# A change to a kernel

A Trainium2 kernel in Tile. Each change is traced through the code before it is run; then its result is given, and at the end why.

## The inputs

From the reference program:

~~~python
kernel_name = 'mk_adj_preln_d4_adj_64_f64ac3'
~~~

The reference program's inputs, by name, type and shape:

~~~text
x: float32 [16, 1024, 64]
adj: float32 [16, 1024, 1024]
nodemask: bool [16, 1024]
L0_gnn_W1: float32 [64, 64]
L0_gnn_b1: float32 [64]
L0_gnn_W2: float32 [64, 64]
L0_gnn_b2: float32 [64]
L0_gnn_W_ih: float32 [192, 64]
L0_gnn_b_ih: float32 [192]
L0_gnn_W_hh: float32 [192, 64]
L0_gnn_b_hh: float32 [192]
L1_gnn_kernel: float32 [64, 64]
L2_gnn_W1: float32 [64, 128]
L2_gnn_b1: float32 [128]
L2_gnn_W2: float32 [128, 64]
L2_gnn_b2: float32 [64]
~~~

## The kernel

This version passes the check below. Parts that the changes do not touch are left out, as marked.

~~~python
from contextlib import ExitStack
import concourse.bass as bass
import concourse.tile as tile
from concourse import mybir
from concourse.bass import ds
from concourse.masks import make_identity
from concourse._compat import with_exitstack
F32 = mybir.dt.float32
F16 = mybir.dt.float16
BF16 = mybir.dt.bfloat16
I32 = mybir.dt.int32
U8 = mybir.dt.uint8
AF = mybir.ActivationFunctionType
ALU = mybir.AluOpType
AX = mybir.AxisListType
P = 128
EPS = 1e-5
# ... lines 18 to 24 stand in the diff
    (4, 4, 112, 128),
    (8, 24, 52, 64),
    (32, 32, 28, 32),
    (64, 32, 21, 32),
    (96, 32, 16, 16),
)
NFLAT = sum(r // 2 * k for _, r, k, _ in HEAVY)
NSLOT = sum(r // 2 * s for _, r, _, s in HEAVY)
NCOL = NFLAT // P
LIGHT = (((1,), 16), ((2, 3), 10), ((4, 5, 6, 7), 8))
ROUNDS = {1: 2, 2: 2, 3: 1, 4: 1, 5: 1, 6: 1, 7: 1}
OFFS = {}
for _ts, _k in LIGHT:
    for _t in _ts:
# ... lines 39 to 45 stand in the diff
        n *= 2
    layers, p = [], 1
    while p < n:
        k = p
        while k >= 1:
            layer = []
            for j in range(k % p, n - k, 2 * k):
                for i in range(min(k, n - j - k)):
                    if (i + j) // (2 * p) == (i + j + k) // (2 * p) and i + j + k < n_keys:
                        layer.append((i + j, i + j + k))
            if layer:
                layers.append(sorted(layer))
# ... lines 58 to 60 left out
def strided_runs(idx):
    runs, out = [], []
    for i in idx:
        if runs and sum(runs[-1]) == i:
            runs[-1][1] += 1
        else:
            runs.append([i, 1])
    while runs:
        s, ln = runs[0]
        best = [0]
        for b in range(1, len(runs)):
            if runs[b][1] == ln:
# ... lines 73 to 75 left out
                for c in mem[1:]:
                    if runs[c][0] == s + st * len(keep):
                        keep.append(c)
                if len(keep) > len(best):
                    best = keep
        st = runs[best[1]][0] - s if len(best) > 1 else 0
        out.append((s, st, len(best), ln))
        runs = [r for c, r in enumerate(runs) if c not in best]
    return out
def in_two_buffers(n_keys):
    at, plan = [0] * n_keys, []
    for layer in odd_even_layers(n_keys):
        groups = {}
        for i, j in layer:
            groups.setdefault((at[i], at[j], j - i), []).append(i)
        ops = []
        for (bi, bj, d), lows in sorted(groups.items()):
            for s, st, nr, ln in strided_runs(lows):
                ops.append((bi, bj, s, s + d, st, nr, ln))
        for i, j in layer:
            at[i] ^= 1
            at[j] ^= 1
        plan.append(ops)
# ... lines 99 to 109 stand in the diff
            if not ready:
                later = [s[2] for s in self.stages if s[2] > self.now]
                self.now = min(later)
                continue
            s = ready[0]
            s[3] = None
            try:
                y = next(s[1])
            except StopIteration:
                self.done.add(s[0])
# ... lines 120 to 123 left out
            elif isinstance(y, str):
                self.done.add(y)
            else:
                s[2] = self.now + y
class Clocked:
    def __init__(self, engine, order):
        self.engine, self.order = engine, order
    def __getattr__(self, name):
        f = getattr(self.engine, name)
        def call(*args, **kw):
# ... lines 134 to 142 left out
            self.order.now += (cols + 151) / 960
# ... lines 144 to 146 left out
def kernel_body(
    ctx: ExitStack,
    tc: tile.TileContext,
    x: bass.AP,
    adj: bass.AP,
    nodemask: bass.AP,
    g_W1: bass.AP,
    g_b1: bass.AP,
    g_W2: bass.AP,
    g_b2: bass.AP,
    W_ihT: bass.AP,
    b_ih: bass.AP,
    W_hhT: bass.AP,
    b_hh: bass.AP,
    kern: bass.AP,
    q_W1: bass.AP,
    q_b1: bass.AP,
    q_W2: bass.AP,
    q_b2: bass.AP,
    out: bass.AP,
):
    nc = tc.nc
    B, N, H = x.shape
    NT = N // P
# ... lines 171 to 177 stand in the diff
    make_identity(nc, ident)
    ident16 = const.tile([P, P], BF16, name="ident16")
    nc.vector.tensor_copy(ident16, ident)
    identh = const.tile([P, P], F16, name="identh")
    nc.vector.tensor_copy(identh, ident)
    offdiag = const.tile([P, P], BF16, name="offdiag")
    nc.vector.tensor_scalar(offdiag, ident, -1.0, 1.0, ALU.mult, ALU.add)
    offdiagh = const.tile([P, P], F16, name="offdiagh")
    nc.vector.tensor_scalar(offdiagh, ident, -1.0, 1.0, ALU.mult, ALU.add)
    onesh = const.tile([P, N], F16, name="onesh")
# ... lines 188 to 226 left out
    flag_i = const.tile([1, B + 1], I32, name="flag_i")
    def over_h(v):
        return v[:, :, None].to_broadcast([P, NT, H])
    def lists_for_all():
        lc = main.enter_context(tc.tile_pool(name="lc", bufs=1))
        st = main.enter_context(tc.tile_pool(name="st", bufs=3))
        ap_ = main.enter_context(tc.tile_pool(name="ap", bufs=1))
        wp = main.enter_context(tc.tile_pool(name="wp", bufs=1))
        qp = main.enter_context(tc.tile_pool(name="qp", bufs=1))
        ps1 = main.enter_context(tc.tile_pool(name="ps1", bufs=4, space=bass.MemoryType.PSUM))
        ps2 = main.enter_context(tc.tile_pool(name="ps2", bufs=2, space=bass.MemoryType.PSUM))
        def bank(dtype=F32):
            return ps1.tile([P, 512 * 4 // mybir.dt.size(dtype)], dtype, name="bank", tag="bank")
        def bank2():
            return ps2.tile([P, N], F32, name="bank2", tag="bank2")
        iota1 = lc.tile([P, N], F16, name="iota1")
        nc.gpsimd.iota(iota1, [[1, N]], base=1, channel_multiplier=0, allow_small_or_imprecise_dtypes=True)
        nid = lc.tile([P, NT], F32, name="nid")
        nc.gpsimd.iota(nid, [[P, NT]], base=0, channel_multiplier=1, allow_small_or_imprecise_dtypes=True)
        rev = lc.tile([P, NT], F32, name="rev")
        nc.vector.tensor_scalar(rev, nid, -1.0, float(N - 1), ALU.mult, ALU.add)
        sel = lc.tile([2 * NT, N], F16, name="sel")
        sel1 = wp.tile([2 * NT, N], F32, name="sel1", tag="am", bufs=2)
        selc = lc.tile([2 * NT, 1], F32, name="selc")
        nc.gpsimd.iota(selc, [[1, 1]], base=0, channel_multiplier=1, allow_small_or_imprecise_dtypes=True)
        nc.gpsimd.iota(
            sel1.rearrange("k (t p) -> k t p", p=P), [[1, NT], [0, P]], base=0, channel_multiplier=0,
            allow_small_or_imprecise_dtypes=True,
        )
        sel2 = wp.tile([2 * NT, N], F32, name="sel2", tag="am", bufs=2)
        nc.vector.tensor_scalar(sel2, sel1, float(NT), selc[:, 0:1], ALU.add, ALU.is_equal)
        nc.vector.tensor_scalar(sel1, sel1, selc[:, 0:1], float(N), ALU.is_equal, ALU.mult)
        nc.vector.tensor_add(sel, sel1, sel2)
        pad = lc.tile([P, 96], F32, name="pad")
# ... lines 261 to 269 stand in the diff
            o = OFFS[ts[0]]
            nc.gpsimd.iota(
                kid[:, o : o + k * len(ts)].rearrange("p (a k) -> p a k", k=k), [[0, len(ts)], [1, k]],
                base=0, channel_multiplier=0, allow_small_or_imprecise_dtypes=True,
            )
        nc.gpsimd.iota(kid[:, NLIGHT:NW], [[1, 256]], base=0, channel_multiplier=0, allow_small_or_imprecise_dtypes=True)
        wts = lc.tile([P, 3], F32, name="wts")
        for i in range(3):
            nc.vector.memset(wts[:, i : i + 1], QWEIGHTS[i])
        cap = lc.tile([P, NT], F32, name="cap")
        nc.vector.memset(cap, 0.0)
        for r0, nr, k, _ in HEAVY:
            if nr >= 32:
                nc.vector.memset(cap[r0 : r0 + nr, 0:1], float(k - 1))
        capr = lc.tile([32, 1], F32, name="capr")
        nc.gpsimd.iota(capr, [[1, 1]], base=0, channel_multiplier=1, allow_small_or_imprecise_dtypes=True)
# ... lines 286 to 292 stand in the diff
        nc.vector.memset(endm[32:64, SEG_B : SEG_B + 1], 1.0)
        nc.vector.memset(endm[64:128, SEG_C - 1 : SEG_C], 1.0)
        order = Order()
        V = Clocked(nc.vector, order)
# ... lines 297 to 304 stand in the diff
                "wd": dram.tile([2, NSLOT], BF16, name=f"wd{i}"),
                "tab": dram.tile([N + 1, H], F32, name=f"tab{i}"),
                "agg": dram.tile([N, H], F32, name=f"agg{i}"),
# ... lines 308 to 316 stand in the diff
            for r in range(n):
                V.max(dst[0:parts, 8 * r : 8 * r + 8], vals[0:parts])
                yield 0
                if r < n - 1:
                    V.match_replace(
                        scratch[0:parts], dst[0:parts, 8 * r : 8 * r + 8], vals[0:parts], 0.0
                    )
                    vals = scratch
        def prep(b, S):
            d = D[b % 3]
            S["X"] = X = st.tile([P, NT, H], F32, name="X")
            nc.sync.dma_start(X, x[b].rearrange("(t p) h -> p t h", p=P))
            nm8 = ap_.tile([P, NT], U8, name="nm8", bufs=2)
            nc.sync.dma_start(nm8, nodemask[b])
            S["nm"] = nm = st.tile([P, NT], F32, name="nm")
            V.tensor_copy(nm, nm8)
# ... lines 333 to 339 stand in the diff
                yield 4.0 if t == 0 else 2.0
                pt = bank2()
                for m in range(NT):
                    nc.tensor.transpose(pt[:, m * P : (m + 1) * P], a[:, m * P : (m + 1) * P], ident)
                nc.scalar.copy(adjT[:, :, t * P : (t + 1) * P], pt.rearrange("p (m n) -> p m n", n=P))
                nb = ap_.tile([P, N], F16, name="nb", bufs=2)
# ... lines 346 to 352 stand in the diff
                nc.scalar.activation(junk, a, AF.Copy, accum_out=rs[:, t : t + 1])
            yield 5.0
# ... lines 355 to 364 stand in the diff
            V.tensor_copy(dr[:, 0:NT], deg)
            V.tensor_copy(dr[:, NT : 2 * NT], rev)
            pdr = bank(F16)
            nc.tensor.transpose(pdr[0 : 2 * NT, 0:P], dr, identh)
            yield 1.0
            drT = ap_.tile([2 * NT, P], F16, name="drT", bufs=2)
            V.tensor_copy(drT, pdr[0 : 2 * NT, 0:P])
            yield 0.5
            kb = bank2()
# ... lines 374 to 377 left out
            sg = ap_.tile([P, NT], F32, name="sg", bufs=2)
            for t in range(NT):
                junk = ap_.tile([P, N], BF16, name="junk", bufs=2)
                nc.scalar.activation(
                    junk, kb, AF.Sign, bias=nkey[:, t : t + 1], accum_out=sg[:, t : t + 1]
                )
# ... lines 384 to 405 stand in the diff
            r12 = ap_.tile([P, 2, 2], F32, name="r12", bufs=2)
            V.tensor_copy(r12[:, 0, :], half_i)
            dil = ap_.tile([P, 2], F32, name="dil", bufs=2)
            V.scalar_tensor_tensor(dil, inf[:, :, 1], T_THRESH, inf[:, :, 2], ALU.is_gt, ALU.mult)
            V.tensor_mul(r12[:, 0, :], r12[:, 0, :], dil)
            V.tensor_scalar(r12[:, 1, :], r12[:, 0, :], 2.0, None, ALU.mult)
            cut = ap_.tile([P, 2, 2], F32, name="cut", bufs=2)
# ... lines 413 to 448 stand in the diff
                        nc.gpsimd.indirect_dma_start(
                            out=d["kd"].rearrange("n (w o) -> (n w) o", o=1),
# ... lines 451 to 480 stand in the diff
                nc.scalar.copy(
                    k0p.rearrange("p (s j) -> p s j", s=8), k0d[0:32, :].rearrange("p (j s) -> p s j", s=8)
                )
                nc.sync.dma_start(d["seg"][:, :], k0p)
                sg2 = ap_.tile([P, 2, P], F16, name="sg2", bufs=2)
                nc.sync.dma_start(sg2, d["seg"].rearrange("(g r) (s j) -> (r s) g j", g=2, s=8))
                LH = ap_.tile([P, 32], F16, name="LH", bufs=2)
                yield from rounds(4, LH, k0d, mr)
                LA = ap_.tile([P, 32], F16, name="LA", bufs=2)
                mra = ap_.tile([P, P], F16, name="mra", bufs=2)
                yield from rounds(4, LA, sg2[:, 0, :], mra)
                LB = ap_.tile([P, SEG_C], F16, name="LB", bufs=2)
                mra = ap_.tile([P, P], F16, name="mra", bufs=2)
                yield from rounds(2, LB, sg2[:, 1, :], mra)
                nc.sync.dma_start(d["cl"][0:8, :].rearrange("r (s k) -> (r s) k", s=8), LA[64:128, 0:SEG_C])
                nc.sync.dma_start(d["cl"][8:24, :].rearrange("r (s k) -> (r s) k", s=8), LB)
                cl = ap_.tile([24, 8 * SEG_C], F16, name="cl", bufs=2)
                nc.sync.dma_start(cl, d["cl"][:, :])
                yield 7.0
                LC = ap_.tile([24, 56], F16, name="LC", bufs=2)
                mrc = ap_.tile([24, 8 * SEG_C], F16, name="mrc", bufs=2)
                yield from rounds(7, LC, cl, mrc, 24)
                fe = ap_.tile([P, 32], F16, name="fe", bufs=2)
# ... lines 504 to 506 left out
                base = 0
                for ci, (r0, nr, k, _) in enumerate(HEAVY):
                    o = d["idx"][:, base : base + nr // 2 * k].rearrange("h (a k) -> a h k", k=k)
# ... lines 510 to 520 left out
                    base += nr // 2 * k
            for ts, k in LIGHT:
                o = OFFS[ts[0]]
                V.tensor_copy(
                    L[:, o : o + k * len(ts)].rearrange("p (a k) -> p a k", k=k)[:, :, 0],
                    info[:, ts[0] : ts[-1] + 1, 0],
                )
            V.tensor_tensor(fl[:, 0:NT], info[:, :, 1], cap, ALU.is_gt)
            V.reduce_max(flags[:, b : b + 1], fl, AX.X)
            S["idxL"] = idxL = st.tile([P, NLIGHT], I32, name="idxL")
            V.tensor_copy(idxL, L[:, 0:NLIGHT])
            ih = ap_.tile([2 * NCOL, P], F16, name="ih", bufs=2)
            nc.sync.dma_start(ih, d["idx"].rearrange("h (c p) -> (h c) p", p=P))
            yield 6.0
            pih = bank(F16)
            nc.tensor.transpose(pih[:, 0 : 2 * NCOL], ih, identh[0 : 2 * NCOL, 0 : 2 * NCOL])
            yield 1.0
            S["idxH"] = idxH = st.tile([P, 2, NCOL], I32, name="idxH")
            V.tensor_copy(idxH.rearrange("p h c -> p (h c)"), pih[:, 0 : 2 * NCOL])
            nz = ap_.tile([P, NLIGHT], F32, name="nz", bufs=1)
            V.tensor_scalar(nz, L[:, 0:NLIGHT], 0.0, None, ALU.is_gt)
            mm = ap_.tile([P, NT], F32, name="mm", bufs=2)
            mx = ap_.tile([P, NW], F32, name="mx", tag="rank")
            for ts, k in LIGHT:
                o, n = OFFS[ts[0]], len(ts)
                g = mm[:, ts[0] : ts[-1] + 1]
                V.reduce_sum(g, nz[:, o : o + k * n].rearrange("p (a k) -> p a k", k=k), AX.X)
                V.tensor_copy(
                    mx[:, o : o + k * n].rearrange("p (a k) -> p a k", k=k), g[:, :, None].to_broadcast([P, n, k])
                )
            V.tensor_copy(mx[:, NLIGHT:NW], m0.to_broadcast([P, 256]))
            V.tensor_scalar(mx, mx, -1.0, None, ALU.add)
            u = ap_.tile([P, 3, NW], F32, name="u", tag="ks2")
            for i in range(3):
                V.scalar_tensor_tensor(u[:, i, :], mx, -TAUS[i], kid, ALU.mult, ALU.add)
# ... lines 556 to 564 left out
            base = 0
            for r0, nr, _, s in HEAVY:
                nc.sync.dma_start(
                    d["wd"][:, base : base + nr // 2 * s].rearrange("h (a k) -> a h k", k=s),
                    w[r0 : r0 + nr, NLIGHT : NLIGHT + s],
                )
                base += nr // 2 * s
            yield 5.0
        def layernorm_relu(X, h=None):
            s = wp.tile([P, NT], F32, name="ln_s", bufs=2)
            V.reduce_sum(s, X, AX.X)
            V.tensor_scalar(s, s, -1.0 / H, None, ALU.mult)
# ... lines 577 to 587 left out
            V.scalar_tensor_tensor(h, xc, 0.0, over_h(v), ALU.max, ALU.mult)
# ... lines 589 to 591 left out
        def transposed(h, dst):
            pt = bank2()
            for t in range(NT):
                nc.tensor.transpose(pt[0:H, t * P : (t + 1) * P], h[:, t, :], ident)
            nc.scalar.copy(dst, pt[0:H, :])
        def back(srcT):
            pa = bank()
            for t in range(NT):
                nc.tensor.transpose(pa[:, t * H : (t + 1) * H], srcT[:, t * P : (t + 1) * P], ident[0:H, 0:H])
            return pa.rearrange("p (t h) -> p t h", h=H)
        def dense01(b, S):
            X, adjT, rs = S["X"], S["adjT"], S["rs"]
            h = yield from layernorm_relu(X)
# ... lines 605 to 608 left out
            pm = bank2()
            for i in range(NH):
                sl = slice(i * 512, (i + 1) * 512)
                nc.tensor.matmul(pm[0:H, sl], w1, cat[0:H, sl], start=True, stop=True)
            nc.scalar.activation(m1T[0:H], pm[0:H, :], AF.Relu, bias=b1)
            yield 5.0
            p2 = bank()
# ... lines 616 to 622 left out
            pm = bank2()
            for i in range(NH):
                sl = slice(i * 512, (i + 1) * 512)
                for m in range(NT):
                    nc.tensor.matmul(
                        pm[0:H, sl], m2[:, m, :], adjT[:, m, sl], start=(m == 0), stop=(m == NT - 1)
                    )
            yield 12.0
            nc.scalar.activation(cat[H:P, :], pm[0:H, :], AF.Relu)
# ... lines 632 to 634 left out
            for g in range(2):
                pg = bank2()
# ... lines 637 to 642 left out
                gs = slice(4 * g, 4 * g + 4)
# ... lines 644 to 655 left out
            h = yield from layernorm_relu(X)
# ... lines 657 to 663 left out
            V.scalar_tensor_tensor(dinv, rs, 0.0, dinv, ALU.is_gt, ALU.mult)
            pk = bank()
# ... lines 666 to 672 left out
            pm = bank2()
            for i in range(NH):
                sl = slice(i * 512, (i + 1) * 512)
                for m in range(NT):
                    nc.tensor.matmul(
                        pm[0:H, sl], tr[:, m, :], adjT[:, m, sl], start=(m == 0), stop=(m == NT - 1)
# ... lines 679 to 681 left out
            nc.scalar.copy(g1[0:H], pm[0:H, :])
# ... lines 683 to 689 left out
            V.scalar_tensor_tensor(X, u1, 0.0, X, ALU.max, ALU.add)
            S["h2"] = yield from layernorm_relu(X, st.tile([P, NT, H], F32, name="h2"))
            yield 0
            nc.sync.dma_start(D[b % 3]["tab"][1 : N + 1, :].rearrange("(t p) h -> p t h", p=P), S["h2"])
            yield 3.5
        def gather(b, dst, idx):
            nc.gpsimd.indirect_dma_start(
# ... lines 697 to 702 stand in the diff
            S["hb"] = hb = [qp.tile([P, NSLOT], F32, name="hb0"), None]
            S["wb"] = wb = qp.tile([P, NSLOT], BF16, name="wb")
            for i in range(2):
                nc.sync.dma_start(wb[i * H : (i + 1) * H, :], d["wd"][i : i + 1, :].to_broadcast([H, NSLOT]))
            base = 0
            for _, nr, k, s in HEAVY:
                if s > k:
                    nc.scalar.copy(
                        hb[0][:, base : base + nr // 2 * s].rearrange("p (a s) -> p a s", s=s)[:, :, k:s],
                        pad[:, 0 : nr // 2 * (s - k)].rearrange("p (a s) -> p a s", s=s - k)
                        if nr // 2 * (s - k) <= 96
                        else pad[:, 0 : s - k][:, None, :].to_broadcast([P, nr // 2, s - k]),
                    )
                base += nr // 2 * s
            for c0 in range(0, NCOL, 8):
                nc_ = min(8, NCOL - c0)
                ghs = []
                pt = None
                def turn(j):
                    nc.tensor.transpose(
                        pt[:, j * P : (j + 1) * P], ghs[j].rearrange("p i h -> p (i h)"), ident
                    )
                for j in range(nc_):
# ... lines 726 to 739 stand in the diff
                yield 1.0
                f0, f1 = c0 * P, (c0 + nc_) * P
                fb = sb = 0
                for _, nr, k, s in HEAVY:
                    n = nr // 2
                    lo, hi = max(f0, fb), min(f1, fb + n * k)
                    pieces = []
                    while lo < hi:
                        a, r = divmod(lo - fb, k)
                        if r == 0 and hi - lo >= k:
                            m = (hi - lo) // k
                            pieces.append((lo, a, m, 0, k))
                            lo += m * k
                        else:
                            ln = min(k - r, hi - lo)
                            pieces.append((lo, a, 1, r, ln))
                            lo += ln
                    for q, a, m, r, ln in pieces:
                        nc.scalar.copy(
# ... lines 759 to 764 left out
        if True:
            def reversed_last(v):
# ... lines 767 to 769 left out
                return bass.AP(tensor=v.tensor, offset=v.offset + step * (n - 1), ap=ap)
            def merges(bufs, cur, width, p, unit):
                src, dst = bufs[cur], bufs[1 - cur]
# ... lines 773 to 780 left out
                def mirror(v, q):
# ... lines 782 to 784 left out
                    return bass.AP(
# ... lines 786 to 788 left out
                def plain(v, q):
# ... lines 790 to 792 left out
                    return bass.AP(tensor=v.tensor, offset=v.offset, ap=ap[:-1] + [[unit, q], [1, unit]])
                lo, hi = parts(src, p, True)
                ol, oh = parts(dst, p, True)
                if p == 1:
                    V.tensor_tensor(ol, lo, hi, ALU.min)
                    V.tensor_tensor(oh, lo, hi, ALU.max)
                else:
                    V.tensor_tensor(plain(ol, p), plain(lo, p), mirror(hi, p), ALU.min)
                    V.tensor_tensor(plain(oh, p), mirror(lo, p), plain(hi, p), ALU.max)
                cur = 1 - cur
                k = p // 2
                while k >= 1:
                    src, dst = bufs[cur], bufs[1 - cur]
                    lo, hi = parts(src, k, False)
                    ol, oh = parts(dst, k, False)
                    yield 0
                    V.tensor_tensor(ol, lo, hi, ALU.min)
                    V.tensor_tensor(oh, lo, hi, ALU.max)
# ... lines 811 to 814 left out
        def sort_heavy(b, S):
# ... lines 816 to 820 left out
            while p < 256:
                width = sum(n for n, (_, _, _, s) in zip(sizes, HEAVY) if s >= 2 * p)
                cur = yield from merges(hb, cur, width, p, 1)
# ... lines 824 to 826 left out
            base = pair = 0
            for (_, nr, k, s), n in zip(HEAVY, sizes):
                v = hb[ends[s]][:, base : base + n].rearrange("p (a s) -> p a s", s=s)[:, :, 0:k]
                wv = wb[:, base : base + n].rearrange("p (a s) -> p a s", s=s)[:, :, 0:k]
# ... lines 831 to 833 left out
                base += n
                pair += nr // 2
            pa = bank()
            nc.tensor.transpose(pa[0:64, 0:P], agh, ident)
            yield 1.0
            aghT = qp.tile([64, P], F32, name="aghT", bufs=2)
            nc.scalar.copy(aghT, pa[0:64, 0:P])
            nc.sync.dma_start(d["agg"][0:P, :].rearrange("(a h) c -> a (h c)", h=2), aghT)
# ... lines 842 to 851 stand in the diff
            if True:
                n, o = len(ts), OFFS[ts[0]]
                sb_ = [S[k], qp.tile([P, n * k * H], F32, name=f"o{k}", tag="other")]
                if k in (8, 16):
                    cur, p = 0, 1
                    while p < k:
                        cur = yield from merges(sb_, cur, n * k, p, H)
                        p *= 2
                    where = [cur] * k
                else:
                    for ops in net10:
                        yield 0
                        for bi, bj, s, e, stp, nr, ln in ops:
                            def at(y, first):
                                v = y.rearrange("x (t r) -> x t r", t=n)
                                ap = [list(q) for q in v.ap]
                                return bass.AP(
# ... lines 869 to 877 left out
                for bf in range(2):
                    for s, stp, nr, ln in strided_runs([i for i in range(k) if where[i] == bf]):
                        for q in range(nr):
                            for t in range(n) if ln < k else [None]:
                                sl = slice(s + q * stp, s + q * stp + ln)
                                if t is None:
                                    sv = vs[bf].rearrange("p t k h -> p (t k) h")
                                    dv = vs[0].rearrange("p t k h -> p (t k) h")
                                    V.tensor_mul(
                                        dv, sv, w[:, o : o + n * k][:, :, None].to_broadcast([P, n * k, H])
                                    )
                                else:
                                    V.tensor_mul(
                                        vs[0][:, t, sl, :], vs[bf][:, t, sl, :],
                                        wl[:, t, sl][:, :, None].to_broadcast([P, ln, H]),
# ... lines 893 to 896 left out
                nc.sync.dma_start(
                    d["agg"][ts[0] * P : (ts[-1] + 1) * P, :].rearrange("(t p) h -> p t h", p=P), ag
                )
        def dense23(b, S):
            d = D[b % 3]
            X, nm, rs, h2 = S["X"], S["nm"], S["rs"], S["h2"]
            zz = t2("zz")
            for t in range(NT):
                nc.gpsimd.indirect_dma_start(
# ... lines 906 to 912 stand in the diff
            yield 4.0
            uT = wp.tile([P, N], F32, name="uT", tag="big")
            pu = bank2()
            for i in range(NH):
                sl = slice(i * 512, (i + 1) * 512)
                nc.tensor.matmul(pu[:, sl], v1, zT[0:H, sl], start=True, stop=True)
# ... lines 919 to 921 left out
            py = bank()
# ... lines 923 to 928 left out
            V.tensor_mul(y2, py.rearrange("p (t h) -> p t h", h=H), over_h(nm))
            V.tensor_add(X, X, y2)
            h = yield from layernorm_relu(X)
            pm = bank2()
            for m in range(NT):
                am = wp.tile([P, N], F32, name="am", tag="am", bufs=2)
                nc.sync.dma_start(am, d["adjT"][m * P : (m + 1) * P, :])
                for i in range(NH):
                    sl = slice(i * 512, (i + 1) * 512)
                    nc.tensor.matmul(pm[0:H, sl], h[:, m, :], am[:, sl], start=(m == 0), stop=(m == NT - 1))
# ... lines 939 to 941 left out
            nc.scalar.copy(g3[0:H], pm[0:H, :])
# ... lines 943 to 947 left out
            rd = wp.tile([P, NT], F32, name="rd", bufs=2)
            V.scalar_tensor_tensor(rd, rs, 0.0, rs, ALU.is_equal, ALU.add)
            V.reciprocal(rd, rd)
            V.tensor_mul(u3, u3, over_h(rd))
            res = t2("res")
            V.tensor_add(res, X, u3)
            nc.sync.dma_start(out[b].rearrange("(t p) h -> p t h", p=P), res)
        def after(*names):
            return lambda: all(n in order.done for n in names)
# ... lines 957 to 962 stand in the diff
                yield after(f"mid{b - 1}")
            yield after(f"adjT{b}")
            yield from dense01(b, S)
        def gathers(b, S):
            yield after(f"prep{b}", f"mid{b}")
            if b:
                yield after(f"heavy{b - 1}")
            yield from gather_heavy(b, S)
            yield f"gh{b}"
            for ts, k in LIGHT:
                if b:
                    yield after(f"light{b - 1}.{k}")
                yield from gather_light(b, S, ts, k)
                yield f"gl{b}.{k}"
        def sorts(b, S):
            if b:
                yield after(f"sort{b - 1}")
            yield after(f"gh{b}")
            yield from sort_heavy(b, S)
            yield f"heavy{b}"
            for ts, k in LIGHT:
                yield after(f"gl{b}.{k}")
                yield from sort_light(b, S, ts, k)
                yield f"light{b}.{k}"
            yield 4.0
        def rear(b, S):
            if b:
                yield after(f"rear{b - 1}")
            yield after(f"sort{b}")
            yield from dense23(b, S)
        for b in range(B):
            S = {}
            for name, stage in (("rear", rear), ("mid", middle), ("prep", front), ("gath", gathers), ("sort", sorts)):
                order.add(f"{name}{b}", stage(b, S))
        first = {"rear": 0, "mid": 1, "gath": 2, "prep": 3, "sort": 4}
        order.stages.sort(key=lambda q: first[q[0].rstrip("0123456789")])
        order.run()
        pf = bank()
# ... lines 1001 to 1008 left out
    flag_d = dram.tile([B, 1], I32, name="flag_d")
    nc.sync.dma_start(flag_d.rearrange("b o -> o b"), flag_i[:, 0:B])
    state = ctx.enter_context(tc.tile_pool(name="state", bufs=1))
    ones_n = state.tile([P, N], BF16, name="ones_n")
    nc.vector.memset(ones_n, 1.0)
    ps1 = ctx.enter_context(tc.tile_pool(name="ps1", bufs=2, space=bass.MemoryType.PSUM))
    ps2 = ctx.enter_context(tc.tile_pool(name="ps2", bufs=3, space=bass.MemoryType.PSUM))
    def bank(dtype=F32):
        return ps1.tile([P, 512 * 4 // mybir.dt.size(dtype)], dtype, name="bank", tag="bank")
    def bank2():
        return ps2.tile([P, N], F32, name="bank2", tag="bank2")
    def over_h(v):
        return v[:, :, None].to_broadcast([P, NT, H])
    def one_graph(b):
        X = state.tile([P, NT, H], F32, name="X")
# ... lines 1024 to 1026 left out
        nm = state.tile([P, NT], F32, name="nm")
        nc.vector.tensor_copy(nm, nm8)
# ... lines 1029 to 1031 left out
        pos1 = state.tile([P, NT, 3], F32, name="pos1")
        with tc.tile_pool(name="mask", bufs=1) as mp:
            nb = mp.tile([P, NT, N], BF16, name="nb")
            rank = mp.tile([P, NT, N], F16, name="rank")
            for t in range(NT):
# ... lines 1037 to 1040 left out
                pt = bank2()
                for m in range(NT):
                    nc.tensor.transpose(pt[:, m * P : (m + 1) * P], a[:, m * P : (m + 1) * P], ident)
                nc.scalar.copy(
# ... lines 1045 to 1047 left out
                nc.vector.tensor_scalar(nb[:, t, :], a, 0.0, None, ALU.is_gt)
                dg = nb[:, t, t * P : (t + 1) * P]
                nc.vector.tensor_mul(dg, dg, offdiag)
                nc.vector.tensor_tensor_scan(rank[:, t, :], ones_n, nb[:, t, :], 0.0, ALU.mult, ALU.add)
            nc.vector.tensor_scalar(rs, rs, 1.0, None, ALU.add)
            deg = mp.tile([P, NT], F32, name="deg")
            nc.vector.tensor_copy(deg, rank[:, :, N - 1])
            half_i = mp.tile([P, NT], I32, name="half_i")
            nc.vector.tensor_scalar(half_i, deg, 1.0, None, ALU.add)
# ... lines 1057 to 1060 left out
            nc.vector.scalar_tensor_tensor(dil, deg, T_THRESH, nm, ALU.is_gt, ALU.mult)
            cut = mp.tile([P, 2, NT], F32, name="cut")
            for i in range(2):
                nc.vector.tensor_scalar(cut[:, i], half, float(i + 1), 1.0, ALU.mult, ALU.add)
                nc.vector.tensor_mul(cut[:, i], cut[:, i], dil)
                nc.vector.tensor_scalar(cut[:, i], cut[:, i], -1.0, None, ALU.add)
            rem = mp.tile([P, NT, N], BF16, name="rem")
            for t in range(NT):
                e2 = mp.tile([P, N], BF16, name="e2", bufs=2)
                nc.vector.tensor_scalar(e2, rank[:, t, :], cut[:, 1, t : t + 1], None, ALU.is_equal)
                nc.vector.scalar_tensor_tensor(
                    e2, rank[:, t, :], cut[:, 0, t : t + 1], e2, ALU.is_equal, ALU.add
                )
                nc.vector.tensor_mul(rem[:, t, :], e2, nb[:, t, :])
            for m in range(NT):
                pr = bank(BF16)
# ... lines 1077 to 1085 left out
            pc = bank()
# ... lines 1087 to 1095 left out
            for i, tau in enumerate(TAUS):
                nc.vector.tensor_scalar(pos1[:, :, i], pc[:, 0:NT], tau, 1.0 - tau, ALU.mult, ALU.add)
        with tc.tile_pool(name="work", bufs=1) as wp:
            def layernorm_relu():
                s = wp.tile([P, NT], F32, name="ln_s", bufs=2)
                nc.vector.reduce_sum(s, X, AX.X)
                nc.vector.tensor_scalar(s, s, -1.0 / H, None, ALU.mult)
# ... lines 1103 to 1134 left out
            pm = bank2()
            for i in range(NH):
                sl = slice(i * 512, (i + 1) * 512)
# ... lines 1138 to 1146 left out
            pm = bank2()
            for i in range(NH):
                sl = slice(i * 512, (i + 1) * 512)
# ... lines 1150 to 1200 left out
            while k <= N:
                j = k // 2
                while j >= 1:
                    src, dst = srt
                    if k == N and j == 1:
                        dst = last[:, 1 : N + 1]
# ... lines 1207 to 1228 left out
            with tc.tile_pool(name="chan", bufs=2) as cp:
                for c in range(H):
# ... lines 1231 to 1237 left out
                    for t in range(NT):
                        cnt = bank2()
                        for i in range(NH):
                            sl = slice(i * 512, (i + 1) * 512)
# ... lines 1242 to 1265 left out
            for i in range(NH):
                sl = slice(i * 512, (i + 1) * 512)
# ... lines 1268 to 1281 left out
            rd = wp.tile([P, NT], F32, name="rd")
# ... lines 1283 to 1296 left out
_OUT = ((16, 1024, 64), "float32")
# ... lines 1298 to 1302 left out
):
# ... lines 1304 to 1307 left out
    nm = a(nodemask).view(_np.uint8).reshape(16, 8, 128).transpose(0, 2, 1)
# ... lines 1309 to 1328 left out
    for name, v in ins.items():
        v = _np.ascontiguousarray(v)
        arrays[f"in_{name}_dram"] = v
        args.append(nc.dram_tensor(f"in_{name}_dram", v.shape, mybir.dt.from_np(v.dtype), kind="ExternalInput").ap())
    args.append(nc.dram_tensor("out_dram", _OUT[0], mybir.dt.from_np(_np.dtype(_OUT[1])), kind="ExternalOutput").ap())
# ... lines 1334 to 1337 left out
~~~

## The check

Each version is built for the chip and then run in the instruction-level simulator with its race detector on. The run must end, and the outputs must be finite and agree with the reference within bounds. A version can fail by a data race, a semaphore race, a deadlock, NaN or inf, wrong values, a read of memory that it has not written, or a refusal by the build. The simulator fills memory that was never written with NaN and refuses most reads of bytes that still belong to an earlier tile. Tile gives a tile its slot at its first write; tiles of one tag take their slots in the order in which the code first writes them, while other ready work may be reordered; a deadlock over slots is found when the kernel is built.

## Change 1, to the kernel above

~~~diff
--- before.py
+++ after.py
@@ -18,7 +18,7 @@
 TAUS = (0.25, 0.5, 0.75)
 QWEIGHTS = (0.25, 0.5, 0.25)
 T_THRESH = 10.0
-FAR = 1e30
+FAR = 1e15
 NOWHERE = 4194304.0
 HEAVY = (
     (0, 4, 208, 256),
@@ -39,7 +39,7 @@
         OFFS[_t] = sum(k for ts, k in LIGHT for t in ts if t < _t)
 NLIGHT = sum(k * len(ts) for ts, k in LIGHT)
 SEG_A, SEG_B, SEG_C = 26, 14, 16
-CAP = {1: 15, 2: 9, 3: 8, 4: 7, 5: 7, 6: 7, 7: 7}
+USED = {1: 14, 2: 10, 3: 9, 4: 7, 5: 6, 6: 5, 7: 4}
 def odd_even_layers(n_keys):
     n = 1
     while n < n_keys:
@@ -99,11 +99,14 @@
     return plan, at
 class Order:
     def __init__(self):
-        self.now = 0.0
+        self.now = self.pool = 0.0
         self.stages = []
         self.done = set()
     def add(self, name, gen):
         self.stages.append([name, gen, 0.0, None])
+    def on_pool(self, us):
+        self.pool = max(self.pool, self.now) + us
+        return self.pool - self.now + 3.0
     def run(self):
         while self.stages:
             ready = [s for s in self.stages if s[2] <= self.now and (s[3] is None or s[3]())]
@@ -171,7 +174,6 @@
     G = 3 * H
     HQ = q_W1.shape[1]
     NH = N // 512
-    RW = N + 8
     const = ctx.enter_context(tc.tile_pool(name="const", bufs=1))
     dram = ctx.enter_context(tc.tile_pool(name="dram", bufs=1, space=bass.MemoryType.DRAM))
     ident = const.tile([P, P], F32, name="ident")
@@ -261,9 +263,6 @@
         nc.vector.memset(pad, FAR)
         zero1 = lc.tile([P, 1], F16, name="zero1")
         nc.vector.memset(zero1, 0.0)
-        rowoff = lc.tile([P, 2, 2], F32, name="rowoff")
-        nc.gpsimd.iota(rowoff, [[P, 2], [0, 2]], base=0, channel_multiplier=1, allow_small_or_imprecise_dtypes=True)
-        nc.vector.tensor_scalar(rowoff, rowoff, float(RW), -1.0, ALU.mult, ALU.add)
         NW = NLIGHT + 256
         kid = lc.tile([P, NW], F32, name="kid")
         for ts, k in LIGHT:
@@ -286,7 +285,7 @@
         nc.vector.tensor_scalar(capr, capr, 8.0, float(N), ALU.is_lt, ALU.mult)
         nc.vector.tensor_scalar(cap[0:32, 0:1], capr, float(HEAVY[2][2] - 1), None, ALU.add)
         for t in range(1, NT):
-            nc.vector.memset(cap[:, t : t + 1], float(CAP[t]))
+            nc.vector.memset(cap[:, t : t + 1], float(USED[t] - 1))
         endm = lc.tile([P, 32], F16, name="endm")
         nc.vector.memset(endm, 0.0)
         nc.vector.memset(endm[0:32, SEG_A : SEG_A + 1], 1.0)
@@ -297,8 +296,7 @@
         D = []
         for i in range(3):
             d = {
-                "kd": dram.tile([N, RW], F16, name=f"kd{i}"),
-                "pos": dram.tile([N + 1, 1], F32, name=f"pos{i}"),
+                "kd": dram.tile([N, N], F16, name=f"kd{i}"),
                 "seg": dram.tile([32, N], F16, name=f"seg{i}"),
                 "cl": dram.tile([24, 8 * SEG_C], F16, name=f"cl{i}"),
                 "idx": dram.tile([2, NFLAT], F16, name=f"idx{i}"),
@@ -308,9 +306,6 @@
                 "adjT": dram.tile([N, N], F32, name=f"adjT{i}"),
             }
             nc.sync.dma_start(d["tab"][0:1, :], pad[0:1, 0:H])
-            nowhere = lc.tile([1, 1], F32, name=f"nowhere{i}")
-            nc.vector.memset(nowhere, NOWHERE)
-            nc.sync.dma_start(d["pos"][0:1, :], nowhere)
             D.append(d)
         net10, at10 = in_two_buffers(LIGHT[1][1])
         def rounds(n, dst, vals, scratch, parts=P):
@@ -333,7 +328,6 @@
             S["adjT"] = adjT = ap_.tile([P, NT, N], F32, name="adjT")
             S["rs"] = rs = st.tile([P, NT], F32, name="rs")
             deg = ap_.tile([P, NT], F32, name="deg", bufs=2)
-            kx = ap_.tile([P, NT, RW], F16, name="kx")
             for t in range(NT):
                 a = ap_.tile([P, N], F32, name="a", bufs=2)
                 nc.sync.dma_start(a, adj[b, t * P : (t + 1) * P, :])
@@ -346,7 +340,9 @@
                 V.tensor_scalar(nb, a, 0.0, None, ALU.is_gt)
                 dg = nb[:, t * P : (t + 1) * P]
                 V.tensor_mul(dg, dg, offdiagh)
-                V.tensor_mul(kx[:, t, 0:N], nb, iota1)
+                kx = ap_.tile([P, N], F16, name="kx", bufs=2)
+                V.tensor_mul(kx, nb, iota1)
+                nc.sync.dma_start(d["kd"][t * P : (t + 1) * P, :], kx)
                 junk = ap_.tile([P, N], BF16, name="junk", bufs=2)
                 nc.scalar.activation(junk, nb, AF.Copy, accum_out=deg[:, t : t + 1])
                 junk = ap_.tile([P, N], BF16, name="junk", bufs=2)
@@ -355,10 +351,10 @@
             V.tensor_scalar(rs, rs, 1.0, None, ALU.add)
             yield f"adjT{b}"
             nc.sync.dma_start(d["adjT"].rearrange("(m p) n -> p m n", p=P), adjT)
-            V.tensor_scalar(kx[:, :, N], nid, 1.0, None, ALU.add)
-            V.tensor_copy(kx[:, :, N + 1], deg)
-            V.tensor_copy(kx[:, :, N + 2], nm)
-            V.memset(kx[:, :, N + 3 : RW], 0.0)
+            trip = ap_.tile([P, NT, 3], F16, name="trip", bufs=2)
+            V.tensor_scalar(trip[:, :, 0], nid, 1.0, None, ALU.add)
+            V.tensor_copy(trip[:, :, 1], deg)
+            V.tensor_copy(trip[:, :, 2], nm)
             nkey = ap_.tile([P, NT], F32, name="nkey", bufs=2)
             V.scalar_tensor_tensor(nkey, deg, -float(N), rev, ALU.mult, ALU.subtract)
             dr = ap_.tile([P, 2 * NT], F16, name="dr", bufs=2)
@@ -384,22 +380,38 @@
             yield 13.0
             S["posi"] = posi = st.tile([P, NT], I32, name="posi")
             V.tensor_scalar(posi, sg, 0.5, 0.5 * (N - 1), ALU.mult, ALU.add)
-            posr = ap_.tile([P, NT], F32, name="posr", bufs=2)
-            V.tensor_scalar(posr, posi, float(RW), None, ALU.mult)
-            nc.sync.dma_start(d["pos"][1 : N + 1, :].rearrange("(t p) o -> p (t o)", p=P), posr)
-            for t in range(NT):
+            pos1 = ap_.tile([P, NT], F32, name="pos1", bufs=2)
+            V.tensor_scalar(pos1, sg, 0.5, 0.5 * (N + 1), ALU.mult, ALU.add)
+            pm = bank2()
+            for t in range(NT):
+                oh = ap_.tile([P, N], F16, name="oh", bufs=2)
+                V.tensor_scalar(oh, iota1, pos1[:, t : t + 1], None, ALU.is_equal)
+                for i in range(NH):
+                    sl = slice(i * 512, (i + 1) * 512)
+                    nc.tensor.matmul(pm[0:3, sl], trip[:, t, :], oh[:, sl], start=(t == 0), stop=(t == NT - 1))
+            yield 1.5
+            byr = ap_.tile([3, N], F32, name="byr")
+            nc.scalar.copy(byr, pm[0:3, :])
+            yield 1.2
+            pb = bank()
+            for t in range(NT):
+                nc.tensor.transpose(pb[:, 3 * t : 3 * t + 3], byr[:, t * P : (t + 1) * P], ident[0:3, 0:3])
+            yield 2.0
+            info = ap_.tile([P, NT, 3], F32, name="info", bufs=2)
+            V.tensor_copy(info.rearrange("p t c -> p (t c)"), pb[:, 0 : 3 * NT])
+            idn = ap_.tile([P, NT], I32, name="idn", bufs=2)
+            V.tensor_scalar(idn, info[:, :, 0], -1.0, None, ALU.add)
+            def ranked(dst, t):
                 nc.gpsimd.indirect_dma_start(
-                    out=d["kd"][:, :],
-                    out_offset=bass.IndirectOffsetOnAxis(ap=posi[:, t : t + 1], axis=0),
-                    in_=kx[:, t, :],
-                    in_offset=None,
-                )
-            yield 13.0
-            ks2 = ap_.tile([P, 2, RW], F16, name="ks2", tag="ks2")
-            nc.sync.dma_start(ks2, d["kd"][0 : 2 * P, :].rearrange("(t p) w -> p t w", p=P))
-            yield 5.0
-            inf = ap_.tile([P, 2, 3], F32, name="inf", bufs=2)
-            V.tensor_copy(inf, ks2[:, :, N : N + 3])
+                    out=dst, out_offset=None, in_=d["kd"][:, :],
+                    in_offset=bass.IndirectOffsetOnAxis(ap=idn[:, t : t + 1], axis=0),
+                )
+                return order.on_pool(1.2)
+            ks2 = ap_.tile([P, 2, N], F16, name="ks2", tag="ks2")
+            for t in range(2):
+                wait = ranked(ks2[:, t, :], t)
+            yield wait
+            inf = info[:, 0:2, :]
             half_i = ap_.tile([P, 2], I32, name="half_i", bufs=2)
             V.tensor_scalar(half_i, inf[:, :, 1], 1.0, None, ALU.add)
             V.tensor_scalar(half_i, half_i, 1, None, ALU.logical_shift_right)
@@ -413,36 +425,24 @@
             for t in range(2):
                 yield 0
                 nbk = ap_.tile([P, N], F16, name="nb", tag="nb", bufs=2)
-                V.tensor_scalar(nbk, ks2[:, t, 0:N], 1.0, None, ALU.min)
+                V.tensor_scalar(nbk, ks2[:, t, :], 1.0, None, ALU.min)
                 rank = ap_.tile([P, N], F16, name="rank", tag="rank")
                 V.tensor_tensor_scan(rank, onesh, nbk, 0.0, ALU.mult, ALU.add)
                 for i in range(2):
                     e = ap_.tile([P, N], F16, name="e", tag="e")
                     V.scalar_tensor_tensor(
-                        e, rank, r12[:, i, t : t + 1], ks2[:, t, 0:N], ALU.is_equal, ALU.mult,
+                        e, rank, r12[:, i, t : t + 1], ks2[:, t, :], ALU.is_equal, ALU.mult,
                         accum_out=cut[:, t, i : i + 1],
                     )
                     yield 0
-            cuti = ap_.tile([P, 2, 2], I32, name="cuti", bufs=2)
-            V.tensor_copy(cuti, cut)
-            crow = ap_.tile([P, 2, 2], F32, name="crow", bufs=2)
-            for t in range(2):
-                for i in range(2):
-                    nc.gpsimd.indirect_dma_start(
-                        out=crow[:, t, i : i + 1],
-                        out_offset=None,
-                        in_=d["pos"][:, :],
-                        in_offset=bass.IndirectOffsetOnAxis(ap=cuti[:, t, i : i + 1], axis=0),
-                    )
-            yield 9.0
             offi = ap_.tile([P, 2, 2, 2], I32, name="offi", bufs=2)
+            none = ap_.tile([P, 2, 2], F32, name="none", bufs=2)
+            V.tensor_scalar(none, cut, 0.0, NOWHERE, ALU.is_equal, ALU.mult)
             own = ap_.tile([P, 2, 2], F32, name="own", bufs=2)
-            V.tensor_scalar(own, cut, 0.0, NOWHERE, ALU.is_equal, ALU.mult)
-            V.tensor_add(own, own, cut)
-            V.tensor_add(offi[:, 0], own, rowoff)
-            V.scalar_tensor_tensor(
-                offi[:, 1], crow, -1.0, inf[:, :, 0:1].to_broadcast([P, 2, 2]), ALU.add, ALU.add
-            )
+            V.scalar_tensor_tensor(own, inf[:, :, 0:1].to_broadcast([P, 2, 2]), float(N), cut, ALU.mult, ALU.add)
+            V.scalar_tensor_tensor(offi[:, 0], own, -float(N + 1), none, ALU.add, ALU.add)
+            V.scalar_tensor_tensor(own, cut, float(N), inf[:, :, 0:1].to_broadcast([P, 2, 2]), ALU.mult, ALU.add)
+            V.scalar_tensor_tensor(offi[:, 1], own, -float(N + 1), none, ALU.add, ALU.add)
             for w in range(2):
                 for t in range(2):
                     for i in range(2):
@@ -451,30 +451,39 @@
                             out_offset=bass.IndirectOffsetOnAxis(ap=offi[:, w, t, i : i + 1], axis=0),
                             in_=zero1,
                             in_offset=None,
-                            bounds_check=N * RW - 1,
+                            bounds_check=N * N - 1,
                             oob_is_err=False,
                         )
-            yield 13.0
-            info = ap_.tile([P, NT, 2], F32, name="info", bufs=2)
+                        wait = order.on_pool(2.2)
+            yield wait
             L = ap_.tile([P, NLIGHT + 1], F16, name="L", bufs=2)
             V.memset(L, 0.0)
             m0 = ap_.tile([P, 1], F32, name="m0", bufs=2)
             fl = ap_.tile([P, 10], F32, name="fl", bufs=2)
             for t in range(NT):
-                ks = ap_.tile([P, RW], F16, name="ks", bufs=2)
-                nc.sync.dma_start(ks, d["kd"][t * P : (t + 1) * P, :])
-                yield 4.0 if t == 0 else 1.5
-                V.tensor_copy(info[:, t, :], ks[:, N : N + 2])
+                if t == 0:
+                    kss = []
+                    for q in range(NT):
+                        if q >= 4:
+                            break
+                        kss.append(ap_.tile([P, N], F16, name="ks", bufs=4))
+                        wait = ranked(kss[q], q)
+                        kss[q] = (kss[q], order.now + wait)
+                ks, due = kss[t]
+                yield max(0.0, due - order.now)
+                if t + 4 < NT:
+                    k4 = ap_.tile([P, N], F16, name="ks", bufs=4)
+                    kss.append((k4, order.now + ranked(k4, t + 4)))
                 mr = ap_.tile([P, N], F16, name="mr")
                 if t:
                     o = OFFS[t] + 1
-                    yield from rounds(ROUNDS[t], L[:, o : o + 8 * ROUNDS[t]], ks[:, 0:N], mr)
+                    yield from rounds(ROUNDS[t], L[:, o : o + 8 * ROUNDS[t]], ks, mr)
                     continue
                 k0d = ap_.tile([P, N], F16, name="k0d", tag="rank")
                 V.tensor_scalar(
                     k0d, iota1, info[:, 0, 0:1], info[:, 0, 0:1], ALU.is_equal, ALU.mult
                 )
-                V.tensor_add(k0d, k0d, ks[:, 0:N])
+                V.tensor_add(k0d, k0d, ks)
                 junk = ap_.tile([P, N], BF16, name="junk", bufs=2)
                 nc.scalar.activation(junk, k0d, AF.Sign, accum_out=m0)
                 k0p = ap_.tile([32, N], F16, name="k0p", tag="e")
@@ -697,6 +706,7 @@
                 out=dst, out_offset=None, in_=D[b % 3]["tab"][:, :],
                 in_offset=bass.IndirectOffsetOnAxis(ap=idx, axis=0),
             )
+            return order.on_pool(1.2)
         def gather_heavy(b, S):
             d = D[b % 3]
             idxH = S["idxH"]
@@ -726,14 +736,14 @@
                     gh = qp.tile([P, 2, H], F32, name="gh", bufs=8)
                     ghs.append(gh)
                     for i in range(2):
-                        gather(b, gh[:, i, :], idxH[:, i, c0 + j : c0 + j + 1])
+                        wait = gather(b, gh[:, i, :], idxH[:, i, c0 + j : c0 + j + 1])
                         yield 1.15
                     if j >= 3:
                         if pt is None:
                             pt = bank2()
                         turn(j - 3)
                 for j in range(max(0, nc_ - 3), nc_):
-                    yield 2.0
+                    yield max(1.5, wait - 1.2 * (2 * (nc_ - 1 - j)))
                     if pt is None:
                         pt = bank2()
                     turn(j)
@@ -842,10 +852,18 @@
         def gather_light(b, S, ts, k):
             n, o = len(ts), OFFS[ts[0]]
             S[k] = qp.tile([P, n * k * H], F32, name=f"s{k}")
-            for j in range(n * k):
-                gather(b, S[k][:, j * H : (j + 1) * H], S["idxL"][:, o + j : o + j + 1])
-                yield 1.15
-            yield 3.0
+            wait = 0.0
+            for t in ts:
+                q = (t - ts[0]) * k
+                if USED[t] < k:
+                    nc.scalar.copy(
+                        S[k][:, (q + USED[t]) * H : (q + k) * H].rearrange("p (k h) -> p k h", h=H),
+                        pad[:, 0:H][:, None, :].to_broadcast([P, k - USED[t], H]),
+                    )
+                for j in range(q, q + USED[t]):
+                    wait = gather(b, S[k][:, j * H : (j + 1) * H], S["idxL"][:, o + j : o + j + 1])
+                    yield 1.15
+            yield wait
         def sort_light(b, S, ts, k):
             d = D[b % 3]
             w = S["w"]
@@ -906,7 +924,8 @@
                     out=zz[:, t, :], out_offset=None, in_=d["agg"][:, :],
                     in_offset=bass.IndirectOffsetOnAxis(ap=S["posi"][:, t : t + 1], axis=0),
                 )
-            yield 12.0
+                wait = order.on_pool(1.0)
+            yield wait
             V.tensor_add(zz, zz, h2)
             zT = wp.tile([P, N], F32, name="zT", tag="big2")
             transposed(zz, zT[0:H])
@@ -957,6 +976,8 @@
         def front(b, S):
             if b:
                 yield after(f"free{b - 1}", f"prep{b - 1}")
+            if b >= 3:
+                yield after(f"rear{b - 3}")
             yield from prep(b, S)
         def middle(b, S):
             if b:
~~~

### Trace

1. The hunks, in order.
- `FAR` 1e30 to 1e15: the value in `pad` and `tab` row 0.
- `CAP` replaced by `USED`: slot counts per light tile.
- `Order.pool`, `on_pool`: emission timing.
- `RW` and `rowoff` removed.
- `cap[:, t]` becomes `USED[t] - 1`.
- `kd` becomes [N, N]; `pos` and `nowhere` removed.
- `kx` becomes [P, N], bufs=2, stored to `kd` per tile.
- `trip` [P, NT, 3] F16 added.
- One-hot matmul into `pm`, `byr`, transposes into `pb`, `info`, `idn`, gather `ranked`, `ks2`.
- `cuti`, `crow` removed; `offi` recomputed; bound `N * N - 1`.
- `ks` bufs=4 with prefetch by `ranked`.
- `gather` returns a wait; `gather_heavy` yields change.
- `gather_light` gathers `USED[t]` slots and pads the rest.
- `dense23` yield; `front` waits on `rear{b-3}`.

2. The permutation. `posi = 0.5*sg + 511.5` is the rank 0..1023, `pos1 = 0.5*sg + 512.5` is rank+1, and `iota1` runs 1..1024. So `oh[p, r]` is 1 at r = rank. Ids up to 1024 and degrees are exact in F16. `pm[0:3, sl]` is 512 fp32 columns; i=0 writes the first bank of `bank2`, i=1 the second. Each bank gets `start` at t=0 only, so neither group clears the other's bits. `trip` is fully written, three columns, before the first matmul.

3. The transposes. `pb[:, 3t:3t+3]` covers columns 0..23 for t=0..7, fp32 in and out, identity `ident[0:3, 0:3]`. Each column is written once, and `info` reads exactly 0:24. `idn = id - 1` lies in 0..1023, inside `kd`, whose rows 0..1023 the eight `kx` stores wrote. `inf` keeps the old column order: id+1, degree, mask.

4. The zeroing offsets. With id1 the own id+1: `own = id1*1024 + cut`, minus 1025, gives (id1-1)*1024 + (cut-1), the own row. The second is (cut-1)*1024 + (id1-1), the mirror entry. The maximum is 1048575 = `N * N - 1`, exact in fp32. For cut=0 the second form is at least 1 - 1025 + 4194304 = 4193280, above the bound, and `oob_is_err=False` drops it. The scatter follows the reads into `ks2` through data: `offi` depends on `cut`, which reads `ks2`. Both scatter and later gathers name `d["kd"]` whole, which Tile tracks as a tile.

5. The `ks` slots. Can four slots deadlock? At t=0 tiles k0..k3 fill the four slots. After the yield, k4 is written by `ranked(k4, 4)` before k0's readers are emitted. k4 needs k0's release, whose reader is `V.tensor_add(k0d, k0d, ks)`, depending on `info`, `iota1`, k0 and the `rank` tag, none behind k4. At t=1, k5 needs k1, read by `rounds` into `L` and `mr`; at t=3, k7 needs k3; at t=4..7 nothing new is allocated. The first-write order k0..k7 equals the release order, so the tag has no cycle of its own. SBUF: `kx` falls from 16512 to 4096 bytes, `ks` rises from 4128 to 8192, `oh` adds 4096, `byr` 4096; the net is about -240 plus small tiles, so no sum is needed.

6. `gather_light`, tile by tile. `OFFS`: 1→0, 2→16, 3→26, 4→36, 5→44, 6→52, 7→60; `NLIGHT` = 68.
- t=1, k=16, `USED` 14: pad 14..15, gather 0..13.
- t=2, k=10, `USED` 10: no pad, gather 0..9.
- t=3, q=10, `USED` 9: pad 19, gather 10..18.
- t=4, k=8: pad 7; t=7, q=24, `USED` 4: pad 28..31, gather 24..27.
Every slot of `S[k]` is written. The pad value equals `tab` row 0, which index 0 fetched before, so padding matches an empty slot. The broadcast read of `pad` has step 0 inside the partition row, in SBUF, on ScalarE. `FAR` 1e15 times a zero weight stays finite.

7. Does `USED` truncate a list? Slot 0 holds the node itself, so `USED[t] - 1` neighbours fit: caps 13, 9, 8, 6, 5, 4, 3 against the former 15, 9, 8, 7, 7, 7, 7. `V.tensor_tensor(fl[:, 0:NT], info[:, :, 1], cap, ALU.is_gt)` compares the sorted degree with the new cap, and `V.reduce_max(flags[:, b : b + 1], fl, AX.X)` raises the flag. Zeroing only shrinks a list, so an unflagged graph has degree ≤ `USED[t] - 1` in every row and loses nothing. A flagged graph reaches `flag_d`; the lines that branch to `one_graph` are left out. The old `info` degree was copied from the sorted row; the new one is the same number. `nz` and `mm` still count from `L`, unchanged for unflagged graphs. For t=3, `ROUNDS` 1 gives 8 neighbours, matching cap 8.

8. PSUM slots across yields. `pm` is held over `yield 1.5` until `nc.scalar.copy(byr, pm[0:3, :])`; `kb` is released by the Sign activations, emitted earlier, on which `pos1` depends. With bufs=2, `dense23` may hold one `bank2` across its loop and `gather_heavy` another. `pm`'s first write then waits until one of those two is released. Those tiles' readers depend on their own stage, such as `gh` gathers and `turn`. Could one depend on prep's later work? `gather_heavy(b)` starts after `prep{b}` and uses nothing of `prep{b+1}`; `pt` is requested only at j ≥ 3 and its inputs are gathers from `tab`. `pm`'s own release needs `oh`, `trip`, ScalarE and the slot of `byr`, which the previous graph's transposes into `pb` release. `oh` bufs=2 is released by the matmuls: t=0,1 fill, and t=2 waits for `pm`, blocking no other tag. `pb` likewise releases by one copy.

9. The removed waits and DRAM reuse. `D[b % 3]["kd"]` is now written at the start of `prep(b)`; its last readers are the `ks` gathers of `prep(b-3)`, long emitted. `d["adjT"]` is read in `dense23(b-3)`; the new `yield after(f"rear{b - 3}")` puts that read before the overwrite in program order. Can the Python order stall? `rear{b-3}` needs `sort{b-3}`, `rear{b-4}`, and upstream only stages of graphs ≤ b-3, so no stage waits on `prep{b}` to finish it. `wait` in `gather_heavy` is assigned in the j loop before use, and the yields are non-negative numbers.

10. Operands. The indirect gathers go from GpSimd, F16 to F16 without cast, 2048-byte rows into SBUF, with I32 indices in SBUF. The `kx` store runs on the sync queue without cast. GpSimd touches no PSUM. The matmul has both operands F16 and fp32 output; each VectorE instruction takes at most one PSUM input.

11. Weighing. No fault follows from the printed lines. Ranked, the remaining risks are a slot deadlock through `ks` or `bank2`, then wrong values through the tighter caps. The riskiest new access is `ranked(k4, t + 4)` writing before the slot's reader is emitted; it closes on `V.tensor_add(k0d, k0d, ks)`, which needs nothing behind k4. The truncation closes on the `cap` comparison into `fl`. The forecast is a pass.

Verdict before the run: it passes the check (chance of passing: 70 in 100).

### Result

The version passed the check. It also gave the right result on a Trainium2 chip.

## Why change 1 passed

A near version deadlocked:

~~~text
DeadlockException: Deadlock detected!
Tile X_4244 (needed by I-4245, InstDMACopy from kernel.py::323) is waiting for a slot of tag 'X' (without tag= or offset=, a tile's tag is its name) of pool 'st' (bufs=3); all of that tag's slots are held by X_1889, X_3068, X_915.
Tile rd_8236 (needed by I-8237, InstTensorScalarPtr from kernel.py::147) is waiting for a slot of tag 'rd' (without tag= or offset=, a tile's tag is its name) of pool 'wp' (bufs=2); all of that tag's slots are held by rd_4785, rd_6518.
[cut]
~~~

From that version to this one:

~~~diff
--- before.py
+++ after.py
@@ -19,5 +19,5 @@
 QWEIGHTS = (0.25, 0.5, 0.25)
 T_THRESH = 10.0
-FAR = 1e30
+FAR = 1e15
 NOWHERE = 4194304.0
 HEAVY = (
@@ -977,4 +977,6 @@
             if b:
                 yield after(f"free{b - 1}", f"prep{b - 1}")
+            if b >= 3:
+                yield after(f"rear{b - 3}")
             yield from prep(b, S)
         def middle(b, S):
~~~

The easiest place to break was slot reuse across graphs. `S["X"] = X = st.tile([P, NT, H], F32, name="X")` lives in `st`, a pool with bufs=3, and its last reader is `V.tensor_add(res, X, u3)` at the end of `dense23`. So `prep(b)` can load X only after `rear{b - 3}` has finished.

The rule comes from the message and the check's description: a tile waits for a free slot of its tag, and a cycle over slots is a deadlock. The near version lacks `yield after(f"rear{b - 3}")`; the other line that differs, `FAR`, changes only a stored value and no slot. There a fourth tile, `X_4244`, waits while `X_1889`, `X_3068` and `X_915` hold the three slots, and `rd_8236` waits on the two `rd` slots of `wp`. The message is cut, so the cycle is not named. Likely `prep(b)` was emitted ahead of unfinished rear work of graph b-3, which then queued behind it on a shared tag.

The kernel before the change has the same `X` lines and no guard. Likely its longer fixed yields in `prep` (`yield 13.0`, `yield 9.0`) kept the front from running three graphs ahead (not run). The `on_pool` waits altered that emission order. The added wait makes it structural: every reader of graph b-3's X is emitted before graph b's load.

The trace in hindsight. Step 9 reached the deciding line, `yield after(f"rear{b - 3}")`, and showed it cannot stall the order, but credited it only with `d["adjT"]` reuse. It missed the `X` slots of `st` (bufs=3), which the near version's message names; step 11 ranked `ks` and `bank2` as the deadlock risks instead. Two details are false, and the verdict turned on neither. The sizes that step 5 lists sum to -160 bytes, not about -240. Step 8 says `pt` is requested only at j ≥ 3, but `NCOL` is 18, so the last chunk has two columns and requests `pt` at j = 0 in the second loop. Offsets, bounds and `OFFS` recount correctly. Step 7 rested on the left-out branch to `one_graph`; step 8 on left-out lines that write `kb` and read `pt` and on a partial view of `bank2` holders; step 4 on Tile's tracking of `d["kd"]`. The pass settles the `ks` and `bank2` slot doubts for this build, and the tighter caps for these inputs.

To carry over. When a change retimes the yields of a multi-graph pipeline in Tile, list each tile that lives from the first stage to the last (here `X`, `nm`, `rs` and `posi`, bufs=3) and check that an explicit wait keeps the first stage of graph b behind the tile's last reader in graph b - bufs.
